# A change to a kernel

A Trainium2 kernel in raw Bass for eight cores. Each change is traced through the code before it is run; then its result is given, and at the end why.

## The inputs

From the reference program:

~~~python
kernel_name = 'mk_seq_preln_d1_jaxref_1024_8fc87c'
def setup_inputs(seed: int = 0):
    np.random.seed(seed)
    _w = jnp.asarray
    def _L0_attn_setup():
        import jax, jax.numpy as jnp
        import numpy as np
        import math
        N_HEADS, D_HEAD, D_MODEL = (16, 64, 1024)
        B, S = (4, 2048)
        NEG_MASK = -100000.0
        key = jax.random.key(seed)
        ks = jax.random.split(key, 9)
        bound = math.sqrt(6.0 / (D_MODEL + D_HEAD))
        def w(k):
            return jax.random.uniform(k, (N_HEADS, D_MODEL, D_HEAD), jnp.float32, -bound, bound)
        return {'x': jax.random.normal(ks[0], (B, S, D_MODEL), jnp.float32), 'Q_w': w(ks[1]), 'Q_b': jnp.zeros((N_HEADS, D_HEAD), jnp.float32), 'K_w': w(ks[2]), 'K_b': jnp.zeros((N_HEADS, D_HEAD), jnp.float32), 'V_w': w(ks[3]), 'V_b': jnp.zeros((N_HEADS, D_HEAD), jnp.float32), 'O_w': jax.random.uniform(ks[4], (N_HEADS, D_HEAD, D_MODEL), jnp.float32, -bound, bound), 'O_b': jnp.zeros((D_MODEL,), jnp.float32)}
    _L0_attn_in = _L0_attn_setup()
    def _L0_ffn_setup():
        import jax, jax.numpy as jnp
        import numpy as np
        B, S, D_MODEL, D_HIDDEN = (4, 2048, 1024, 4096)
        def act_quant(x):
            scale = 127.0 / jnp.clip(jnp.max(jnp.abs(x), axis=-1, keepdims=True), 1e-05)
            return jnp.clip(jnp.round(x * scale), -128, 127) / scale
        def weight_quant(w):
            scale = 1.0 / jnp.clip(jnp.mean(jnp.abs(w)), 1e-05)
            return jnp.clip(jnp.round(w * scale), -1, 1) / scale
        def bit_linear(x, w):
            xq = x + jax.lax.stop_gradient(act_quant(x) - x)
            wq = w + jax.lax.stop_gradient(weight_quant(w) - w)
            return jnp.einsum('bsd,hd->bsh', xq, wq)
        def depthwise_conv1d(x_bcl, w, b):
            y = jax.lax.conv_general_dilated(x_bcl, w, window_strides=(1,), padding=[(1, 1)], dimension_numbers=('NCH', 'OIH', 'NCH'), feature_group_count=x_bcl.shape[1])
            return y + b[None, :, None]
        key = jax.random.key(seed)
        ks = jax.random.split(key, 5)
        lim1 = 1.0 / np.sqrt(D_MODEL)
        lim2 = 1.0 / np.sqrt(D_HIDDEN)
        limc = 1.0 / np.sqrt(3.0)
        return {'x': jax.random.normal(ks[0], (B, S, D_MODEL), dtype=jnp.float32), 'w1': jax.random.uniform(ks[1], (D_HIDDEN, D_MODEL), jnp.float32, -lim1, lim1), 'conv_w': jax.random.uniform(ks[2], (D_HIDDEN, 1, 3), jnp.float32, -limc, limc), 'conv_b': jax.random.uniform(ks[3], (D_HIDDEN,), jnp.float32, -limc, limc), 'w2': jax.random.uniform(ks[4], (D_MODEL, D_HIDDEN), jnp.float32, -lim2, lim2)}
    _L0_ffn_in = _L0_ffn_setup()
    _d = {
        "L0_attn_x": _L0_attn_in["x"],
        "L0_attn_Q_w": _L0_attn_in["Q_w"],
        "L0_attn_Q_b": _L0_attn_in["Q_b"],
        "L0_attn_K_w": _L0_attn_in["K_w"],
        "L0_attn_K_b": _L0_attn_in["K_b"],
        "L0_attn_V_w": _L0_attn_in["V_w"],
        "L0_attn_V_b": _L0_attn_in["V_b"],
        "L0_attn_O_w": _L0_attn_in["O_w"],
        "L0_attn_O_b": _L0_attn_in["O_b"],
        "L0_ffn_w1": _L0_ffn_in["w1"],
        "L0_ffn_conv_w": _L0_ffn_in["conv_w"],
        "L0_ffn_conv_b": _L0_ffn_in["conv_b"],
        "L0_ffn_w2": _L0_ffn_in["w2"],
    }
    _x0 = _d["L0_attn_x"]
    _d["L0_attn_x"] = jax.random.normal(jax.random.fold_in(jax.random.key(seed), 1), (16, 2048, 1024), dtype=_x0.dtype)
    del _x0
    return _d
~~~

## The kernel

This version passes the check below. Parts that the changes do not touch are left out, as marked.

~~~python
import contextlib
import numpy as np
import concourse.bass as bass
import concourse.mybir as mybir
from concourse.bass_utils import run_bass_kernel_spmd
F32 = mybir.dt.float32
BF16 = mybir.dt.bfloat16
F16 = mybir.dt.float16
FP8 = mybir.dt.float8e4
AF = mybir.ActivationFunctionType
ALU = mybir.AluOpType
AX = mybir.AxisListType
# ... lines 13 to 25 left out
def plan_front(nseq, NP):
    NTL = nseq * NP
    NU = 4 * NTL
    NEVER = 1e9
    steps = [(t, hp, kc) for t in range(NTL) for hp in range(8) for kc in range(4 * (t % NP + 1))]
# ... lines 31 to 37 left out
    at = {}
# ... lines 39 to 41 left out
    for t in range(NTL):
        for u in range(4):
            if t >= 1:
                xf.append(("R", 4 * (t - 1) + u))
            if 4 * (t + 1) + u + 1 < NU:
                xf.append(("L", 4 * (t + 1) + u + 1))
    xf += [("R", 4 * (NTL - 1) + u) for u in range(4)]
    xf_slot = {what: k for k, what in enumerate(xf)}
    PIECES = dict(xT=1, K=8, Q=8, V=8, N=4, B=1, turn=1, O=9, xqT=1, OB=8, W=1)
    COST = dict(xT=0.6, K=0.225, Q=0.225, V=0.225, N=0.225, B=0.1, turn=0.35, O=0.225, xqT=0.75,
                OB=0.225, W=0.3)
    count = dict.fromkeys(PIECES, 0)
    HOP = 0.2
    def put(eng, item, dur, after=0.0):
        clock[eng] = max(clock[eng], after + HOP) + dur
        order[eng].append(item)
        return clock[eng]
    def when(time, fn):
        later.append((time, len(later) + 1e-3 * len(jobs), fn))
        later.sort(key=lambda e: e[0])
    def known(key, margin=HOP):
        return at.get(key, NEVER) + margin <= clock["pe"]
    def transfer(item, megabytes, after, margin, key=None):
        def start():
            clock["sp"] = max(clock["sp"], clock["pe"]) + 0.35
            clock["dma"] = max(clock["dma"], clock["sp"]) + megabytes / 0.17
            order["sp"].append(item)
            if key is not None:
                at[key] = clock["dma"] + 2.2
        when(after + margin, start)
    def load_rows(k, after):
        if k < len(xf):
            transfer(("xf", k), 0.524, max(after, 53.0) if k > XF_SLOTS else after, 0.8, ("xf", k))
    def rows_free(what, after):
        load_rows(xf_slot[what] + XF_SLOTS, after)
    def idle_piece():
        n = state["xm"]
        if n < NU and known(("rs1", n)) and (n == 0 or known(("xT", n - 1), 0.0)):
            state["xm"] += 1
            at["xm", n] = put("dve", ("xm", n), 0.85)
            rows_free(("L", n), at["xm", n])
            return True
        n = state["stats"]
        if n < min(NU, state["xm"] + 1) and known(("xf", xf_slot["L", n])):
            state["stats"] += 1
            end = put("dve", ("stats", n), 1.75)
            at["rs1", n] = put("pool", ("rs1", n), 1.0, end)
            return True
        n = state["quant"]
        if n < NU and known(("rs2", n)) and (n == 0 or known(("xqT", n - 1), 0.0)):
# ... lines 92 to 98 stand in the diff
            end = put("dve", (kind, i), 1.1 if kind == "min2" and i % 2 else 0.72)
            if kind == "min2" and i % 2:
                at["rs2", i // 2] = put("pool", ("rs2", i // 2), 1.0, end)
            return True
        w = state["ternb"]
        if w < TERN and known(("terna", w)):
            state["ternb"] += 1
            end = put("dve", ("ternb", w), 0.5)
            load_weight(SUMS + w + W_SLOTS, end)
            return True
        w = state["wsum"]
        if w < min(SUMS, state["pace"]) and known(("wl", w)):
            state["wsum"] += 1
            end = put("dve", ("wsum", w), 0.72)
            load_weight(w + W_SLOTS, end)
            return True
        return False
    def load_weight(w, after):
        if w < SUMS + TERN:
            transfer(("wload", w), 0.262, after, 0.8, ("wl", w))
    def idle_pool():
        w = state["terna"]
        if w < min(TERN, state["pace"] - SUMS) and known(("wl", SUMS + w)):
            state["terna"] += 1
            at["terna", w] = put("pool", ("terna", w), 1.55)
            return True
        return False
    def advance():
        while later and later[0][0] <= clock["pe"]:
            later.pop(0)[2]()
        while clock["dve"] <= clock["pe"] and idle_piece():
            pass
        while clock["pool"] <= clock["pe"] and idle_pool():
            pass
    def pe(item, dur, after=0.0):
        clock["pe"] = max(clock["pe"], after) + dur
        order["pe"].append(item)
        advance()
    def squares():
        while True:
            m = state["square"]
            if ("kq", m) not in at or m // 4 > state["ndone"]:
                return
            state["square"] = m + 1
            at["sq", m] = put("pool", ("sq", m), 1.06, at["kq", m])
    def finished(job, kind, n):
        t = clock["pe"]
        if kind == "xT":
            at["xT", n] = t
            at["xh", n] = put("dve", ("xh", n, job), 0.72, t)
        elif kind in "KQ":
            tile, oc = divmod(n, 8)
            eng = "dve" if (tile % NP == 0 and tile > 0) else "act"
            end = put(eng, (kind, n, job), 0.73, t)
            at["kq", 16 * tile + (8 if kind == "Q" else 0) + oc] = end
            when(end, squares)
        elif kind == "V":
            tile = n // 8
            put("act" if tile == 0 or tile % NP == 1 else "dve", ("V", n, job), 0.72, t)
        elif kind == "N":
            end = put("dve", ("N", n, job), 1.4 if n % 4 == 3 else 0.75, t)
            state["ndone"] = n + 1
            squares()
            if n % 4 == 3:
                def root():
                    end = put("pool", ("root", n // 4), 0.65)
                    when(end + HOP, diag)
                def diag():
                    at["dg", n // 4] = put("dve", ("bdiag", n // 4), 0.3)
                when(end + HOP, root)
        elif kind == "B":
            at["cb", n] = put("dve", ("cbias", n, job), 0.2, t)
        elif kind == "turn":
            at["tt", n] = put("dve", ("tt", n, job), 0.45, t)
        elif kind == "O":
            end = put("dve", ("x2", n, job), 0.72, t)
            at["O", n] = t
            halves.extend([("bn2", n), ("max2", n), ("min2", n)])
            if n % 2 == 1:
                rows_free(("R", n // 2), end)
                transfer(("x2", n // 2), 0.262, end, 0.5)
        elif kind == "xqT":
            at["xqT", n] = t
            end = put("dve", ("xqT", n, job), 0.75, t)
            if n % 2 == 1:
                transfer(("xq", n // 2), 0.524, end, 0.3)
        elif kind == "OB":
            at["OB", n] = put("dve", ("OB", n, job), 0.7, t)
# ... lines 187 to 189 left out
        elif kind == "W":
            put("dve", ("wscale", 0, job), 0.5, t)
    def ready(kind, n):
        if kind == "xT":
            return at.get(("xm", n), NEVER)
        if kind in "KQV":
# ... lines 196 to 200 left out
            if kind == "Q" and n >= Q_SLOTS:
                tp, hpp = divmod(n - Q_SLOTS, 8)
                if ("log", step_of[tp, hpp, 4 * (tp % NP) + 3]) not in at:
                    return NEVER
            if t >= NP and t % NP == 0:
# ... lines 206 to 218 left out
        if kind == "O":
            if ("OB", 1) not in at:
                return NEVER
            if n >= 4 and ("xq", n // 2 - 2) not in at:
# ... lines 223 to 225 left out
        if kind == "xqT":
            return at.get(("xq", n), NEVER)
# ... lines 228 to 234 left out
        kind, n = jobs[job]
# ... lines 236 to 242 left out
        for i, (kind, n) in enumerate(pend):
# ... lines 244 to 284 left out
    def attend(st):
# ... lines 286 to 290 left out
        if hp == 4 and kc == 4 * (t % NP):
            flush(lambda k, m: k == "V" and m < 8 * t + 8)
        cols = 8 if kc < 4 * (t % NP) else 8 - 2 * (kc - 4 * (t % NP))
        pe(("attend", st), 0.08 + 0.037 * cols)
        at["att", st] = clock["pe"]
        if kc == 4 * (t % NP) + 3:
            flush(lambda k, m: k == "turn" and m <= n - 2)
            at["av", n] = put("dve", ("norm", n), 1.0, clock["pe"])
            pend.insert(0, ("turn", n))
    def projections(q):
        return ([("N", 4 * q + i) for i in range(2)] + [("K", 8 * q + i) for i in range(8)]
                + [("B", q)] + [("N", 4 * q + i) for i in range(2, 4)]
                + [("Q", 8 * q + i) for i in range(8)] + [("V", 8 * q + i) for i in range(4 if q == NTL - 1 else 8)])
    heavy = [i for i, s in enumerate(steps) if 0 < s[0] < NP]
# ... lines 305 to 307 left out
    for t in range(-1, NTL):
        q = t + 1
        new = [("xT", 4 * q + u) for u in range(4)] if q < NTL and q != 1 else []
# ... lines 311 to 313 left out
        if t == NTL - 1:
            new = [("V", 8 * t + i) for i in range(4, 8)] + new
        if t == NP + 1:
# ... lines 317 to 319 left out
        if q < NTL and q != 1:
# ... lines 321 to 326 left out
        if t == NTL - 1:
            ahead_at = 4 * len(mine) // 8
        for j, st in enumerate(mine):
            hp, kc = steps[st][1:]
            o = max(0, kc - 4 * (t % NP))
            idle(exp_end.get(st - 2, 0.0) + 0.1)
            pe(("logits", st), 0.34 + (0.12 if kc >= 4 * (t % NP) else 0.0) - 0.07 * o)
            at["log", st] = clock["pe"]
            exp_end[st] = put("act", ("exp", st), (1.12, 0.91, 0.69, 0.48)[o],
                              max(clock["pe"], at["cb", t]))
            if t == NTL - 1 and j == ahead_at:
                transfer(("ahead", 0), 1.4, clock["pe"], 2.0)
# ... lines 339 to 343 left out
            if t == NTL - 1:
                state["pace"] = SUMS + TERN * (j + 1) // len(mine)
        if q < NTL:
            flush(lambda k, n: k == "O" or k in "KQ" and n < 8 * q + 8 or k == "N" and n < 4 * q + 4
                  or k == "B" and n <= q or k == "V" and n < 8 * q + (4 if q == NTL - 1 else 8))
    for st in range(len(steps) - LAG, len(steps)):
        attend(st)
    t = NTL - 1
    flush(lambda k, n: True)
    pend += [("xqT", 4 * t + u) for u in range(4)] + [("O", 8 * t + i) for i in range(8)]
    flush(lambda k, n: True)
    while later or halves or state["ternb"] < TERN:
        clock["pe"] += 0.2
        advance()
    return steps, jobs, order, xf, clock
def build_program(nseq, S):
    NP = S // 512
    NT = S // 128
    NCT = S // 512
    SP2 = S + 2
    XQ0 = 32
    nc = bass.Bass("TRN2", target_bir_lowering=False)
    t_x = nc.dram_tensor("x", [nseq, S, D], F32, kind="ExternalInput").ap()
    t_qw = nc.dram_tensor("qw", [128, 8192], F32, kind="ExternalInput").ap()
    t_kw = nc.dram_tensor("kw", [128, 8192], F32, kind="ExternalInput").ap()
    t_vw = nc.dram_tensor("vw", [128, 8192], F32, kind="ExternalInput").ap()
    t_ow = nc.dram_tensor("ow", [128, 8192], F32, kind="ExternalInput").ap()
    t_qb = nc.dram_tensor("qbias", [128, 8], F32, kind="ExternalInput").ap()
    t_kb = nc.dram_tensor("kbias", [128, 8], F32, kind="ExternalInput").ap()
    t_vb = nc.dram_tensor("vbias", [128, 8], F32, kind="ExternalInput").ap()
    t_ob = nc.dram_tensor("obias", [D], F32, kind="ExternalInput").ap()
    t_w1 = nc.dram_tensor("w1", [32, 128, D], F32, kind="ExternalInput").ap()
    t_cw = nc.dram_tensor("cw", [128, 96], F32, kind="ExternalInput").ap()
    t_cb = nc.dram_tensor("cb", [128, 32], F32, kind="ExternalInput").ap()
    t_w2 = nc.dram_tensor("w2", [32, 128, D], F32, kind="ExternalInput").ap()
    t_idb = nc.dram_tensor("ident_bf", [128, 128], BF16, kind="ExternalInput").ap()
    t_idh = nc.dram_tensor("ident_h", [128, 128], F16, kind="ExternalInput").ap()
    t_idf = nc.dram_tensor("ident_f32", [128, 128], F32, kind="ExternalInput").ap()
    t_id8 = nc.dram_tensor("ident_8", [8, 8], F32, kind="ExternalInput").ap()
    t_tri = nc.dram_tensor("trimask", [128, 128], BF16, kind="ExternalInput").ap()
    t_o8 = nc.dram_tensor("ones8s", [8, 128, 8], BF16, kind="ExternalInput").ap()
    t_out = nc.dram_tensor("out", [nseq, S, D], F32, kind="ExternalOutput").ap()
    t_x2s = nc.dram_tensor("x2_s", [nseq, S, D], BF16, kind="Internal").ap()
    t_xqs = nc.dram_tensor("xq_s", [nseq, 128, 8, S + 2 * XQ0], BF16, kind="Internal").ap()
    t_g1s = nc.dram_tensor("g1_s", [nseq, SP2], F32, kind="Internal").ap()
    es = contextlib.ExitStack()
    sem = lambda n: es.enter_context(nc.semaphore(n))
    sb = lambda n, shape, dt: es.enter_context(nc.sbuf_tensor(n, shape, dt))
    ident_bf = sb("c_idb", [128, 128], BF16)
    ones_sq = sb("c_oq", [128, 128], F32)
    mw = sb("c_mw", [128, 2], F32)
    sw = sb("c_sw", [128, 2], F32)
# ... lines 396 to 401 stand in the diff
    xhat = hold_c[:, :]
    held = hold_c[:, :].bitcast(F32)
    G1t, cw_t, cb_t, ident_f32 = held[:, 0:1028], held[:, 1028:1124], held[:, 1124:1156], held[:, 1156:1284]
    xt_loaded = (sem("xt_loaded0"), sem("xt_loaded1"))
    g1_loaded = (sem("g1_loaded0"), sem("g1_loaded1"))
    fc_loaded = sem("fc_loaded")
    steps, jobs, order, xf_order, _ = plan_front(nseq, NP)
    NU = nseq * NT
    es_a = contextlib.ExitStack()
    fa = lambda n, shape, dt: es_a.enter_context(nc.sbuf_tensor(n, shape, dt))
    OW = fa("a_ow", [128, 8192], BF16)
    K_sb = fa("a_k", [128, 8 * S], BF16)
    V_sb = fa("a_v", [128, NT * NH * 65], BF16)
    Q_sb = fa("a_q", [128, Q_SLOTS * 512], BF16)
    ptil = fa("a_pt", [128, 4 * 1024], BF16)
    atok = fa("a_at", [128, 2 * 512], BF16)
    attT = fa("a_tt", [128, TT_SLOTS * 512], BF16)
    xf = fa("a_xf", [128, XF_SLOTS * D], F32)
    xm = fa("a_xm", [128, D], BF16)
    x2 = fa("a_x2", [128, 2 * D], BF16)
    xq16 = fa("a_xq", [128, D], F16)
    xqT = fa("a_xt", [128, 8 * 256], BF16)
    sq = fa("a_sq", [128, 4 * 512], BF16)
    wst = fa("a_ws", [128, W_SLOTS * 512], F32)
    ob_bc = fa("a_ob", [128, D], BF16)
    ident_h = fa("a_idh", [128, 128], F16)
    trimask = fa("a_tri", [128, 128], BF16)
    ones8s = fa("a_o8", [128, 64], BF16)
    ones_b = fa("a_1b", [1, 128], BF16)
    id8 = fa("a_id8", [8, 8], F32)
    dg8 = fa("a_dg8", [8, 8], F32)
    qb_t = fa("a_qb", [128, 8], F32)
    kb_t = fa("a_kb", [128, 8], F32)
    vb_f = fa("a_vbf", [128, 8], F32)
    vb_t = fa("a_vb", [128, 8], BF16)
    Cb = fa("a_cb", [128, 16], F32)
    zrec = fa("a_zr", [128, 8], F32)
    nm = fa("a_nm", [8, 16], F32)
    bn1 = fa("a_bn1", [128, 24], F32)
    mv1 = fa("a_mv1", [128, 4], F32)
    ve1 = fa("a_ve1", [128, 2], F32)
    rs1 = fa("a_rs1", [128, 2], F32)
    bn2 = fa("a_bn2", [128, 24], F32)
    mv2 = fa("a_mv2", [128, 4], F32)
# ... lines 446 to 452 stand in the diff
    wsum = fa("a_wsm", [128, 130], F32)
    Lps = es_a.enter_context(nc.psum_tensor("a_lp", [128, 2048], F32))
    AVps = es_a.enter_context(nc.psum_tensor("a_av", [128, 1024], F32))
    Fps = es_a.enter_context(nc.psum_tensor("a_fp", [128, 1024], F32))
    ident_loaded = sem("ident_loaded")
    const_loaded = sem("const_loaded")
    w_loaded = [[sem(f"w_loaded_{n}{q}") for q in range(4)] for n in "kvqo"]
    ob_loaded = sem("ob_loaded")
    xf_loaded = [sem(f"xf_loaded{i}") for i in range(XF_SLOTS)]
    ws_loaded = [sem(f"ws_loaded{i}") for i in range(W_SLOTS)]
    consts_set = sem("consts_set")
    pads_set = sem("pads_set")
    vb_ready = sem("vb_ready")
    st1_ready = sem("st1_ready")
    ve1_ready = sem("ve1_ready")
    rs1_ready = sem("rs1_ready")
    xm_ready = sem("xm_ready")
    xT_ps = sem("xT_ps")
    xh_ready = sem("xh_ready")
    k_ps = sem("k_ps")
    k_out = sem("k_out")
    q_ps = sem("q_ps")
    q_out = sem("q_out")
    v_ps = sem("v_ps")
    v_out = sem("v_out")
    sq_ready = sem("sq_ready")
    n_ps = sem("n_ps")
    n_out = sem("n_out")
    bnd_sq = sem("bnd_sq")
    bnd_rt = sem("bnd_rt")
    bnd_dg = sem("bnd_dg")
    b_ps = sem("b_ps")
    cb_ready = sem("cb_ready")
    log_ps = sem("log_ps")
    pt_ready = sem("pt_ready")
    av_ps = sem("av_ps")
    zrec_done = sem("zrec_done")
    av_out = sem("av_out")
    tt_ps = sem("tt_ps")
    tt_ready = sem("tt_ready")
    o_ps = sem("o_ps")
    x2_ready = sem("x2_ready")
    st2_ready = sem("st2_ready")
    rs2_ready = sem("rs2_ready")
    xq_ready = sem("xq_ready")
    xqT_ps = sem("xqT_ps")
    xqT_out = sem("xqT_out")
    ob_ps = sem("ob_ps")
    ob_ready = sem("ob_ready")
    wsum_done = sem("wsum_done")
    wtot = sem("wtot")
    w_ps = sem("w_ps")
    wscale = sem("wscale")
    tern_clip = sem("tern_clip")
    tern_done = sem("tern_done")
    x2_spilled = [sem(f"x2_spilled{i}") for i in range(2)]
    xq_spilled = sem("xq_spilled")
    g1_spilled = sem("g1_spilled")
    pad_stored = sem("pad_stored")
    xf_slot = {what: k for k, what in enumerate(xf_order)}
    def bank_of(job):
        return Fps[:, (job % 2) * 512:(job % 2 + 1) * 512]
    def bank_bf(job):
        return bank_of(job).bitcast(BF16)
    def eviction_of(job):
        kind, n = jobs[job]
        done = dict(xT=xh_ready, K=k_out, Q=q_out, V=v_out, N=n_out, B=cb_ready, turn=tt_ready,
                    O=x2_ready, xqT=xqT_out, OB=ob_ready, W=wscale)[kind]
        return done, n + 1
    def wait_xf(engine, what):
        k = xf_slot[what]
        engine.wait_ge(xf_loaded[k % XF_SLOTS], 16 * (k // XF_SLOTS + 1))
    def xf_at(what):
        k = xf_slot[what] % XF_SLOTS
        return k * D
    def q_at(t, hp):
        return (8 * t + hp) % Q_SLOTS * 512
    def w_unit(w):
        src = t_w1 if w < 64 else t_w2
        return src[w % 64 // 2, :, (w % 2) * 512:(w % 2 + 1) * 512]
    with nc.Block() as block:
        @block.sync
        def _(sync):
            def load_xf(k):
                kind, n = xf_order[k]
                if k == XF_SLOTS + 1:
                    sync.wait_ge(w_loaded[1][3], 16)
                if k >= XF_SLOTS:
                    before, m = xf_order[k - XF_SLOTS]
                    if before == "L":
                        sync.wait_ge(xm_ready, m + 1)
                    else:
                        sync.wait_ge(x2_ready, 2 * m + 2)
                s, u = divmod(n, NT)
                sync.dma_start(out=xf[:, (k % XF_SLOTS) * D:(k % XF_SLOTS + 1) * D],
                               in_=t_x[s, u * 128:(u + 1) * 128, :]).then_inc(xf_loaded[k % XF_SLOTS], 16)
            def load_weight(w):
                b = w % W_SLOTS
                if w < W_SLOTS:
                    sync.wait_ge(ob_ready, 2)
                elif w < SUMS + W_SLOTS:
                    sync.wait_ge(wsum_done, w - W_SLOTS + 1)
                else:
                    sync.wait_ge(tern_done, w - SUMS - W_SLOTS + 1)
                sync.dma_start(out=wst[:, b * 512:(b + 1) * 512],
                               in_=w_unit(w % SUMS)).then_inc(ws_loaded[b], 16)
            def load_ahead():
                sync.wait_ge(k_ps, 8 * nseq * NP)
                sync.wait_ge(q_ps, 8 * nseq * NP)
                sync.wait_ge(v_ps, 8 * nseq * NP)
                sync.dma_start(out=cw_t, in_=t_cw[:, :]).then_inc(fc_loaded, 16)
                sync.dma_start(out=cb_t, in_=t_cb[:, :]).then_inc(fc_loaded, 16)
                sync.dma_start(out=ident_f32, in_=t_idf[:, :]).then_inc(fc_loaded, 16)
                sync.wait_ge(pad_stored, 16 * 3 * nseq)
                sync.wait_ge(xq_spilled, 16 * 3)
                sync.dma_start(out=xqt[:, 0:4112].rearrange("p (c t) -> p c t", c=8),
                               in_=t_xqs[0, :, :, XQ0 - 1:XQ0 + 513]).then_inc(xt_loaded[0], 16)
                sync.wait_ge(g1_spilled, 16 * 2)
                sync.dma_start(out=G1t[:, 0:514],
                               in_=t_g1s[0:1, 0:514].broadcast_to([128, 514])).then_inc(g1_loaded[0], 16)
            def spill_x2(n):
                s, u = divmod(n, NT)
                sync.wait_ge(x2_ready, 2 * n + 2)
                sync.dma_start(out=t_x2s[s, u * 128:(u + 1) * 128, :],
                               in_=x2[:, (n % 2) * D:(n % 2 + 1) * D]).then_inc(x2_spilled[n % 2], 16)
            def spill_xq(pair):
                s, v = divmod(pair, NT // 2)
# ... lines 580 to 591 stand in the diff
                sync.wait_ge(pads_set, 1)
                for s in range(nseq):
                    for col in (XQ0 - 1, XQ0 + S):
                        sync.dma_start(out=t_xqs[s, :, :, col:col + 1], in_=zpad[:, :, None],
                                       allow_slow_non_contiguous=True).then_inc(pad_stored, 16)
                    sync.dma_start(out=bass.AP(t_g1s.tensor, s * SP2, [[1, 1], [SP2 - 1, 2]]),
                                   in_=zpadf[0:1, 0:2],
                                   allow_slow_non_contiguous=True).then_inc(pad_stored, 16)
            sync.dma_start(out=ident_bf[:, :], in_=t_idb[:, :]).then_inc(ident_loaded, 16)
            for k in range(XF_SLOTS):
                load_xf(k)
            for item in order["sp"]:
                kind, n = item
                if kind == "xf" and n >= XF_SLOTS:
                    load_xf(n)
                    if n == XF_SLOTS:
                        output_bias()
                elif kind == "wload":
                    if n == 0:
                        pads()
                    load_weight(n)
                elif kind == "ahead":
                    load_ahead()
                elif kind == "x2":
# ... lines 616 to 627 stand in the diff
            def logits(st):
                t, hp, kc = steps[st]
                p = t % NP
                Lp = Lps[:, (st % 2) * 1024:(st % 2 + 1) * 1024]
                o = max(0, (kc - 4 * p) * 128)
                qo = q_at(t, hp)
                if st >= 2:
                    pe.wait_ge(pt_ready, st - 1)
                if kc == 0:
                    pe.wait_ge(q_out, 8 * t + hp + 1)
                    pe.wait_ge(k_out, 8 * t + hp + 1)
                for hh in range(2):
                    h = pe.matmul(Lp[:, hh * 512 + o:(hh + 1) * 512],
                                  K_sb[64 * hh:64 * hh + 64, hp * S + kc * 128:hp * S + (kc + 1) * 128],
                                  Q_sb[64 * hh:64 * hh + 64, qo + o:qo + 512],
                                  start=True, stop=True, tile_position=(64 * hh, 0))
                if kc >= 4 * p:
                    if st == 0:
                        pe.wait_ge(consts_set, 1)
                    for hh in range(2):
                        h = pe.matmul(Lp[:, hh * 512 + o:hh * 512 + o + 128],
                                      trimask[:, :], ident_bf[:, :],
                                      start=False, stop=True, skip_group_check=True)
                h.then_inc(log_ps, 1)
            def attend(st):
                t, hp, kc = steps[st]
                p = t % NP
                pb = (st % 4) * 1024
                n = 8 * t + hp
                pe.wait_ge(pt_ready, st + 1)
                if kc == 0 and n >= 1:
                    pe.wait_ge(av_out, n)
                if hp % 4 == 0 and kc >= 4 * p:
                    pe.wait_ge(v_out, 8 * t + hp + kc - 4 * p + 1)
                for hh in range(2):
                    for qs in range(max(0, kc - 4 * p), 4):
                        vo = (kc * NH + 2 * hp + hh) * 65
                        h = pe.matmul(AVps[:, hh * 512 + qs * 65:hh * 512 + qs * 65 + 65],
                                      ptil[:, pb + hh * 512 + qs * 128:pb + hh * 512 + (qs + 1) * 128],
                                      V_sb[:, vo:vo + 65],
                                      start=(kc == 0 and qs == 0), stop=(kc == 4 * p + qs),
                                      skip_group_check=True)
                if kc == 4 * p + 3:
                    h.then_inc(av_ps, 1)
            def turn_x(job, n):
                bank = bank_bf(job)
                pe.wait_ge(xm_ready, n + 1)
                if n == 0:
# ... lines 676 to 740 left out
            def turn_xq(job, n):
                bank = bank_of(job).bitcast(F16)
                pe.wait_ge(xq_ready, n + 1)
# ... lines 744 to 776 left out
                    keys_queries(job, n, piece, KW, w_loaded[0], k_ps)
                elif kind == "Q":
                    keys_queries(job, n, piece, QW, w_loaded[2], q_ps)
                elif kind == "V":
                    values(job, n, piece)
                elif kind == "N":
                    lengths(job, n, piece)
                elif kind == "B":
                    spread_bound(job, n)
                elif kind == "turn":
                    turn_att(job, n)
                elif kind == "O" and piece == 8:
                    add_bias(job, n)
                elif kind == "O":
                    project(job, n, piece)
                elif kind == "xqT":
                    turn_xq(job, n)
                elif kind == "OB":
                    output_bias(job, n, piece)
                elif kind == "W":
                    weight_totals(job)
        @block.scalar
        def _(act):
            def exponent(st):
                t, hp, kc = steps[st]
                o = max(0, (kc - 4 * (t % NP)) * 128)
                if hp == 0 and kc == 0:
                    act.wait_ge(cb_ready, t + 1)
                act.wait_ge(log_ps, st + 1)
                act.activation(
                    ptil[:, (st % 4) * 1024:(st % 4 + 1) * 1024].rearrange(
                        "p (h q) -> p h q", h=2)[:, :, o:512],
                    Lps[:, (st % 2) * 1024:(st % 2 + 1) * 1024].rearrange(
                        "p (h q) -> p h q", h=2)[:, :, o:512],
                    AF.Exp, scale=0.125, bias=Cb[:, (t % 2) * 8 + hp:(t % 2) * 8 + hp + 1]).then_inc(pt_ready, 1)
            def keys_out(n, job):
                t, oc = divmod(n, 8)
                act.wait_ge(k_ps, n + 1)
                act.activation(K_sb[:, oc * S + (t % NP) * 512:oc * S + (t % NP + 1) * 512], bank_of(job),
                               AF.Identity, bias=kb_t[:, oc:oc + 1]).then_inc(k_out, 1)
            def queries_out(n, job):
                t, oc = divmod(n, 8)
                act.wait_ge(q_ps, n + 1)
                act.activation(Q_sb[:, q_at(t, oc):q_at(t, oc) + 512], bank_of(job),
                               AF.Identity, bias=qb_t[:, oc:oc + 1]).then_inc(q_out, 1)
            def values_out(n, job):
                t, r = divmod(n, 8)
                half, u = divmod(r, 4)
                act.wait_ge(v_ps, n + 1)
# ... lines 826 to 831 stand in the diff
            act.dma_start(out=ident_h[:, :], in_=t_idh[:, :]).then_inc(const_loaded, 16)
            act.dma_start(out=id8[:, :], in_=t_id8[:, :]).then_inc(const_loaded, 16)
            act.dma_start(out=qb_t[:, :], in_=t_qb[:, :]).then_inc(const_loaded, 16)
            act.dma_start(out=kb_t[:, :], in_=t_kb[:, :]).then_inc(const_loaded, 16)
            act.dma_start(out=vb_f[:, :], in_=t_vb[:, :]).then_inc(const_loaded, 16)
            act.wait_ge(const_loaded, 112)
            for item in order["act"]:
                if item[0] == "exp":
                    exponent(item[1])
                elif item[0] == "K":
                    keys_out(*item[1:])
                elif item[0] == "Q":
# ... lines 844 to 849 stand in the diff
            def row_scale(n):
                b = n % 2
                gp.wait_ge(st1_ready, n + 1)
                gp.tensor_tensor(ve1[:, b:b + 1], mv1[:, 2 * b + 1:2 * b + 2], pw[:, 1:2],
                                 ALU.add).then_inc(ve1_ready, 1)
                gp.wait_ge(ve1_ready, n + 1)
                gp.tensor_tensor(rs1[:, b:b + 1], ve1[:, b:b + 1], pw[:, 0:1], ALU.pow).then_inc(rs1_ready, 1)
            def row_scale2(n):
                b = n % 2
                gp.wait_ge(st2_ready, n + 1)
                gp.tensor_tensor(ve2[:, b:b + 1], mv2[:, 2 * b + 1:2 * b + 2], pw[:, 1:2], ALU.add)
                gp.drain()
                gp.tensor_tensor(rs2[:, b:b + 1], ve2[:, b:b + 1], pw[:, 0:1], ALU.pow).then_inc(rs2_ready, 1)
            def square(m):
                t, r = divmod(m, 16)
                w, oc = divmod(r, 8)
                if w == 0:
                    gp.wait_ge(k_out, 8 * t + oc + 1)
                    src = K_sb[:, oc * S + (t % NP) * 512:oc * S + (t % NP + 1) * 512]
                else:
                    gp.wait_ge(q_out, 8 * t + oc + 1)
                    src = Q_sb[:, q_at(t, oc):q_at(t, oc) + 512]
                if m >= 4:
                    gp.wait_ge(n_ps, m // 4)
                gp.tensor_tensor(sq[:, (m % 4) * 512:(m % 4 + 1) * 512], src, src,
                                 ALU.mult).then_inc(sq_ready, 1)
            def root(t):
                gp.wait_ge(bnd_sq, t + 1)
                gp.tensor_tensor(nm[:, 13:14], nm[:, 12:13], pw[0:8, 2:3], ALU.pow).then_inc(bnd_rt, 1)
            def ternary_clip(w):
                b = (SUMS + w) % W_SLOTS
                st = wst[:, b * 512:(b + 1) * 512]
                gp.wait_ge(ws_loaded[b], 16 * ((SUMS + w) // W_SLOTS + 1))
                if w == 0:
                    gp.wait_ge(wscale, 1)
                gp.tensor_scalar(st, st, sw[:, 0:1], MAGIC, ALU.mult, ALU.add)
                gp.drain()
                gp.tensor_scalar(st, st, MAGIC + 1.0, MAGIC - 1.0, ALU.min, ALU.max).then_inc(tern_clip, 1)
            gp.memset(pw[:, 0:1], -0.5)
            gp.memset(pw[:, 1:2], EPS)
            gp.memset(pw[:, 2:3], 0.5)
            gp.memset(zpadf[:, :], 0.0)
            gp.memset(zpad[:, :], 0.0).then_inc(pads_set, 1)
            gp.drain()
            gp.wait_ge(const_loaded, 112)
            for i, W, t_w in ((0, KW, t_kw), (2, QW, t_qw), (1, VW, t_vw)):
                for q in range(4):
                    gp.dma_start(out=W[:, q * 2048:(q + 1) * 2048],
# ... lines 898 to 914 left out
        def _(ve):
# ... lines 916 to 936 left out
            def keys_out(n, job):
                t, oc = divmod(n, 8)
                ve.wait_ge(k_ps, n + 1)
                ve.tensor_scalar(K_sb[:, oc * S + (t % NP) * 512:oc * S + (t % NP + 1) * 512], bank_of(job),
# ... lines 941 to 946 left out
            def values_out(n, job):
# ... lines 948 to 950 left out
                ve.tensor_copy(V_sb.rearrange("p (kt h e) -> p kt h e", kt=NT, h=NH)
                               [:, (t % NP) * 4 + u, 8 * half:8 * half + 8, 0:64],
                               bank_of(job).rearrange("p (h d) -> p h d", h=8)).then_inc(v_out, 1)
            def lengths_out(n, job):
                t, g = divmod(n, 4)
                p = t % NP
# ... lines 957 to 991 left out
            def add_x(i, job):
# ... lines 993 to 997 left out
                if n >= 2 and half == 0:
                    ve.wait_ge(x2_spilled[n % 2], 16 * (n // 2))
                    ve.wait_ge(xq_ready, n - 1)
# ... lines 1001 to 1021 left out
            def quantise(n):
# ... lines 1023 to 1036 left out
                ve.tensor_scalar(g1col[:, n:n + 1], c(6), 1.0 / 127.0, None, ALU.mult)
# ... lines 1038 to 1044 left out
                ve.tensor_scalar(xq16[:, :], x2[:, b * D:(b + 1) * D], c(8), c(9),
                                 ALU.mult, ALU.subtract).then_inc(xq_ready, 1)
# ... lines 1047 to 1072 left out
            def ternary_out(w):
                b = (SUMS + w) % W_SLOTS
                ve.wait_ge(tern_clip, w + 1)
                if w == 0:
                    ve.wait_ge(q_ps, 8 * nseq * NP)
                    ve.wait_ge(k_ps, 8 * nseq * NP)
# ... lines 1079 to 1136 left out
    NTL = nseq * NCT
    NG = NTL * 32
# ... lines 1139 to 1171 left out
    w1_ps = sem("w1_ps")
    h_ready = sem("h_ready")
    dg_ready = sem("dg_ready")
    conv_ps = sem("conv_ps")
    silu_out = sem("silu_out")
    tap_mid = sem("tap_mid")
    tap_two = sem("tap_two")
    tap_sum = sem("tap_sum")
    abs_out = sem("abs_out")
    mx_acc = sem("mx_acc")
    mx_ready = sem("mx_ready")
    mx_ps = sem("mx_ps")
    mx_used = sem("mx_used")
    s2_diag = sem("s2_diag")
    s2_ps = sem("s2_ps")
    s2_ready = sem("s2_ready")
    hs_ready = sem("hs_ready")
    hq_ready = sem("hq_ready")
    w2_ps = sem("w2_ps")
    fin_done = sem("fin_done")
    out_stored = (sem("out_stored0"), sem("out_stored1"))
    def place(G):
        if G < 32 and G % 4 >= 2:
            return ops, (G % 2) * 1024
        return hps, (G % 2) * 1024
    def off(C):
        return C >= OFF_FROM and C % 32 in OFF_HC
    off_before = [0]
    for C in range(NG):
        off_before.append(off_before[-1] + off(C))
    def on_before(C):
        return C - off_before[C]
    def tap(C):
        return taps[:, off_before[C] % 2 * 512:off_before[C] % 2 * 512 + 512]
    with nc.Block() as block:
        @block.sync
        def _(sync):
            def load_unit(u):
                if u >= 4:
                    sync.wait_ge(wu_ready, u - 3)
                sync.dma_start(out=wst[:, (u % 4) * 1024:(u % 4 + 1) * 1024],
                               in_=t_w2[u]).then_inc(wu_loaded[u % 4], 16)
            def load_tile(T):
                s, t = divmod(T, NCT)
                b = T % 2
                if T >= 2:
                    sync.wait_ge(w1_ps, 32 * (T - 1))
                    sync.wait_ge(h_ready, 32 * (T - 1))
# ... lines 1220 to 1225 stand in the diff
                        g1_loaded[b], 16)
            def load_x2(P):
                T, half = divmod(P, 2)
                s, t = divmod(T, NCT)
                if P >= 2:
                    sync.wait_ge(fin_done, 4 * (P - 1))
                for vv in range(2):
                    k = 2 * (P % 2) + vv
                    u = 4 * t + 2 * half + vv
                    sync.dma_start(out=x2t[:, k * D:(k + 1) * D],
                                   in_=t_x2s[s, u * 128:(u + 1) * 128, :]).then_inc(x2_loaded[k], 16)
            def store_out(P):
                T, half = divmod(P, 2)
                s, t = divmod(T, NCT)
                for vv in range(2):
                    u = 4 * t + 2 * half + vv
                    sync.wait_ge(fin_done, 4 * P + 2 * vv + 2)
                    sync.dma_start(out=t_out[s, u * 128:(u + 1) * 128, :],
                                   in_=obuf[:, vv * D:(vv + 1) * D]).then_inc(out_stored[vv], 16)
            for u in range(4):
                load_unit(u)
            for G in range(NG + LAG + 18):
                T, hc = divmod(G, 32)
                for u in w2_units_of(G):
                    if u + 4 < 32:
                        load_unit(u + 4)
                if hc == 5 and T + 1 < NTL:
                    load_tile(T + 1)
                P = (G - 46) // 16
                if G >= 46 and (G - 46) % 16 == 0 and P < 2 * NTL:
                    load_x2(P)
                P = (G - 54) // 16
                if G >= 54 and (G - 54) % 16 == 0 and P < 2 * NTL:
                    store_out(P)
            sync.wait_ge(out_stored[0], 32 * NTL)
            sync.wait_ge(out_stored[1], 32 * NTL)
        @block.tensor
        def _(pe):
            def w1_chunk(G):
                T, hc = divmod(G, 32)
                bank, po = place(G)
                xo = (T % 2) * 4112
                if hc == 0:
                    pe.wait_ge(xt_loaded[T % 2], 16 * (T // 2 + 1))
                if G >= 34 and off(G - 2):
                    pe.wait_ge(h_ready, G - 1)
                elif G >= 34:
                    pe.wait_ge(silu_out, G - 1)
# ... lines 1274 to 1336 left out
            for G in range(NG + LAG):
# ... lines 1338 to 1342 left out
                if hc == 2 and 1 <= T <= NTL:
                    max_turn(T - 1, (G - 1) % 2)
                if hc == 3 and 1 <= T <= NTL:
# ... lines 1346 to 1411 left out
        def _(ve):
# ... lines 1413 to 1515 left out
            for G in range(NG + LAG + 1):
                T, hc = divmod(G, 32)
                P = (G - 54) // 16
                if G >= 54 and (G - 54) % 16 == 0 and P < 2 * NTL:
# ... lines 1520 to 1525 left out
                quant = T >= 1 and 5 <= hc < 21 and T <= NTL
# ... lines 1527 to 1530 left out
                if hc == 1 and 1 <= T <= NTL:
                    max_join(T - 1)
                if hc == 2 and 1 <= T <= NTL:
                    scale_cols(T - 1, (G - 1) % 2)
                if hc == 3 and 1 <= T <= NTL:
# ... lines 1536 to 1545 left out
def _get_nc(nseq, S):
    key = (nseq, S)
    if key not in _CACHE:
        _CACHE[key] = build_program(nseq, S)
    return _CACHE[key]
def kernel(L0_attn_x, L0_attn_Q_w, L0_attn_Q_b, L0_attn_K_w, L0_attn_K_b,
# ... lines 1552 to 1555 left out
    B, S, _ = x.shape
    ncores = 8
    nseq = B // ncores
    nc = _get_nc(nseq, S)
# ... lines 1560 to 1590 left out
    for i in range(ncores):
        m = dict(common)
        m["x"] = np.ascontiguousarray(x[i * nseq:(i + 1) * nseq])
# ... lines 1594 to 1598 left out
~~~

## The check

Each version is built for the chip and then run in the instruction-level simulator with its race detector on. The run must end, and the outputs must be finite and agree with the reference within bounds. A version can fail by a data race, a semaphore race, a deadlock, NaN or inf, wrong values, a read of memory that it has not written, or a refusal by the build. The simulator fills memory that was never written with NaN and refuses most reads of bytes that still belong to an earlier tile. The race detector takes semaphore waits and drains, with what follows from them, as order. Queue order serves between TensorE's matmuls and transposes, except in the row-tile case below; on another engine it does not order a compute instruction's write after an earlier compute instruction's read, whatever the distance. It also counts as data races, when nothing orders them, two engines on one PSUM bank and 32-partition quadrant, reads included; two matmuls from different row tiles of one tiling mode into one bank and quadrant; and two Pool instructions in which different Q7 cores both read or both write the same 16 partitions, the cores being counted from each operand's start partition. A wait on an engine's compute instruction covers its earlier compute instructions. Most reads of SBUF or PSUM bytes last written under another tensor's name are refused, padding included.

## Change 1, to the kernel above

~~~diff
--- before.py
+++ after.py
@@ -92,7 +92,7 @@
             state["quant"] += 1
             at["xq", n] = put("dve", ("quant", n), 2.4)
             if n % 4 == 3:
-                transfer(("g1", n // 4), 0.05, at["xq", n], 1.0)
+                when(at["xq", n] + 4.0, lambda: put("act", ("g1", n // 4), 0.4))
             return True
         if halves:
             kind, i = halves.pop(0)
@@ -396,6 +396,7 @@
     hold_w = sb("h_w", [128, 16384], BF16)
     hold_x = sb("h_x", [128, 8224], BF16)
     hold_c = sb("h_c", [128, 4096], BF16)
+    g1col = sb("a_g1", [128, nseq * S // 128], F32)
     QW, KW, VW = hold_w[:, 0:8192], hold_w[:, 8192:16384], hold_x[:, 0:8192]
     w1q = hold_w[:, :].bitcast(FP8)
     xqt = hold_x[:, :]
@@ -446,7 +447,6 @@
     ve2 = fa("a_ve2", [128, 2], F32)
     rs2 = fa("a_rs2", [128, 2], F32)
     qc = fa("a_qc", [128, 20], F32)
-    g1col = fa("a_g1", [128, NU], F32)
     pw = fa("a_pw", [128, 3], F32)
     zpad = fa("a_zp", [128, 8], BF16)
     zpadf = fa("a_zpf", [1, 2], F32)
@@ -580,12 +580,6 @@
                 sync.wait_ge(xqT_out, 2 * pair + 2)
                 sync.dma_start(out=t_xqs[s, :, :, XQ0 + v * 256:XQ0 + (v + 1) * 256],
                                in_=xqT.rearrange("p (c t) -> p c t", c=8)).then_inc(xq_spilled, 16)
-            def spill_g1(T):
-                s, t = divmod(T, NP)
-                sync.wait_ge(xq_ready, 4 * T + 4)
-                sync.dma_start(out=t_g1s[s, 1 + 512 * t:1 + 512 * (t + 1)].rearrange("(u p) -> p u", p=128),
-                               in_=g1col[:, 4 * T:4 * T + 4],
-                               allow_slow_non_contiguous=True).then_inc(g1_spilled, 16)
             def output_bias():
                 sync.dma_start(out=wst[:, 0:D], in_=t_ob[None, :].broadcast_to([128, D])).then_inc(ob_loaded, 16)
             def pads():
@@ -616,12 +610,9 @@
                     spill_x2(n)
                 elif kind == "xq":
                     spill_xq(n)
-                elif kind == "g1":
-                    spill_g1(n)
             for i in range(2):
                 sync.wait_ge(x2_spilled[i], 16 * (NU // 2))
             sync.wait_ge(xq_spilled, 16 * (NU // 2))
-            sync.wait_ge(g1_spilled, 16 * nseq * NP)
             sync.wait_ge(pad_stored, 16 * 3 * nseq)
         @block.tensor
         def _(pe):
@@ -826,6 +817,12 @@
                 act.copy(V_sb.rearrange("p (kt h e) -> p kt h e", kt=NT, h=NH)
                          [:, (t % NP) * 4 + u, 8 * half:8 * half + 8, 0:64],
                          bank_of(job).rearrange("p (h d) -> p h d", h=8)).then_inc(v_out, 1)
+            def spill_g1(T):
+                s, t = divmod(T, NP)
+                act.wait_ge(xq_ready, 4 * T + 4)
+                act.dma_start(out=t_g1s[s, 1 + 512 * t:1 + 512 * (t + 1)].rearrange("(u p) -> p u", p=128),
+                               in_=g1col[:, 4 * T:4 * T + 4],
+                               allow_slow_non_contiguous=True).then_inc(g1_spilled, 16)
             act.dma_start(out=trimask[:, :], in_=t_tri[:, :]).then_inc(const_loaded, 16)
             act.dma_start(out=ones8s.rearrange("p (hp j) -> p hp j", hp=8),
                            in_=t_o8.rearrange("hp p j -> p hp j")).then_inc(const_loaded, 16)
@@ -844,6 +841,8 @@
                     queries_out(*item[1:])
                 elif item[0] == "V":
                     values_out(*item[1:])
+                elif item[0] == "g1":
+                    spill_g1(item[1])
             act.drain()
         @block.gpsimd
         def _(gp):
@@ -1220,6 +1219,7 @@
                 sync.dma_start(
                     out=xqt[:, b * 4112:(b + 1) * 4112].rearrange("p (c t) -> p c t", c=8),
                     in_=t_xqs[s, :, :, XQ0 - 1 + t * 512:XQ0 + 513 + t * 512]).then_inc(xt_loaded[b], 16)
+                sync.wait_ge(g1_spilled, 16 * min(T + 2, NTL))
                 sync.dma_start(
                     out=G1t[:, b * 514:(b + 1) * 514],
                     in_=t_g1s[s:s + 1, t * 512:t * 512 + 514].broadcast_to([128, 514])).then_inc(
~~~

### Trace

1. The diff, hunk by hunk.
 - `plan_front`: after every fourth `quant`, the planned SP transfer `("g1", n // 4)` becomes an ACT item of 0.4 placed 4.0 after `at["xq", n]`.
 - `g1col`: allocated through `sb` as `[128, nseq * S // 128]` F32, next to `hold_c`; the `fa` allocation is deleted.
 - SP: `spill_g1`, its dispatch branch and the closing `sync.wait_ge(g1_spilled, 16 * nseq * NP)` are deleted.
 - ACT: an equal `spill_g1` issued by `act.dma_start`, plus the dispatch branch.
 - Second block, `load_tile`: new `sync.wait_ge(g1_spilled, 16 * min(T + 2, NTL))` before the G1t load.

2. Sizes. B is 16 over 8 cores, so nseq = 2, S = 2048, NP = NCT = 4, NTL = 8, NU = 32. `nseq * S // 128` is 32, equal to NU. g1col takes 128 bytes per partition. The first front's total does not move; the second front carries 128 bytes more. Its total cannot be formed, as its allocations are left out, and the growth is small.

3. The lambda: does it read a stale `n`? `n` is a local of `idle_piece`; after `when(...)` comes `return True`, so that call never rebinds it to `state["stats"]` or anything else. For n = 3, 7, ..., 31 the items are 0 to 7. The closing loop runs `while later or halves or ...`, and the lambda stands in `later`, so the eighth is put as well. Every `xqT` job needs `at["xq", n]`, so the final flush places all 32 quants first. Eight ACT items result, in ascending order, since quants ascend on one DVE clock.

4. Can ACT hang on `act.wait_ge(xq_ready, 4 * T + 4)`? For T = 0 it needs quant 3, T = 4 needs 20, T = 7 needs 32. Each `quant` gives one increment on `xq16`. The item is appended only after quant 4T+3 is already in DVE's order, and its planned time is 4.0 after that quant's end. For a cycle, quant 4T+3 would need an ACT item standing after the spill, such as a later `exp`. The printed planner places a quant once `rs2` is known, which follows the O job, its `x2`, `bn2` and `min2`, all placed earlier; O in turn rests on `tt` and `exp` items placed earlier still. ACT thus waits only for work whose own ACT ancestors precede it. Some `ready` and `flush` lines are left out, but the new edge always points back to an already placed DVE item, so no cycle appears.

5. SP after the removal. It loses one wait on `xq_ready` per tile, so it can only run freer. `load_ahead` still has `sync.wait_ge(g1_spilled, 16 * 2)`; the two spills now come from ACT. The ahead item is put halfway through the last tile, long after quants 3 and 7, and spills 0 and 1 depend on nothing that follows the ahead load. That wait is met.

6. Does the wait on `xq_ready` cover the column written? `ve.tensor_scalar(g1col[:, n:n + 1], c(6), ...)` comes before the `tensor_scalar` into `xq16` with `.then_inc(xq_ready, 1)`, and a wait on an engine's compute instruction covers its earlier compute instructions. For T = 0 the DMA reads columns 0 to 3; for T = 7, columns 28 to 31. No column is written twice, so a slow DMA has no later writer to meet.

7. The end of the first front no longer waits for `g1_spilled`. `act.drain()` says nothing about a DMA's landing, so spill 7 may still read `g1col` when the second front begins. Could a second-front tensor be laid over those bytes? The tensor now belongs to `es`, with the persistent `hold_*` tensors, so closing `es_a` does not free it. The late read stays on live bytes under its own name. The deleted `fa` line left no second owner.

8. The DRAM side. `load_tile(T)` reads `t_g1s[s, 512t : 512t + 514]`. Spill T writes 1 + 512t up to 512t + 512. The read therefore touches the last element of spill T-1, all of spill T, and the first element of spill T+1.
 - T = 1: reads 512 to 1025; spills 0, 1, 2; wait 48.
 - T = 3: reads 1536 to 2049; spills 2, 3 and the pad column 2049; wait 80 is more than needed.
 - T = 4: new sequence, pad column 0, spills 4 and 5; wait 96.
 - T = 6 and T = 7: wait 128, all eight.
 Tile 0 reads 0 to 513 under the wait for 32. The pads are covered by the kept `pad_stored` waits. Nothing read lies beyond the counted spills.

9. The shared count. `g1_spilled` gathers eight DMAs, and the Trainium skill's page on DMA warns that with two in flight on one semaphore a later DMA's early engines may fill an earlier one's count. Could the wait for 48 be met by pieces of spill 3? On hardware that warning applies in principle when several are in flight. The spill items stand at the pace of attention tiles, and all of them are issued by one queue, ACT. The base kernel's `load_ahead` already waits for 32 on this count with later spills issued unfenced from one queue, and the check accepts that shape; the change keeps a single issuing engine. In the second block SP has no intervening wait from ACT, yet the semaphore shape is the same. A small doubt remains about the detector's view, but no different set of issuers is introduced. At the end, 128 has been awaited, so no spill is outstanding.

10. Legality. `act.dma_start` is used already for constants. The skill's DMA page puts plain loads and stores from ACT on the hardware path, and this transfer is F32 to F32 without cast or accumulation. `allow_slow_non_contiguous=True` travels with it. Each spill is 4 x 128 four-byte runs, far under the per-engine descriptor limit. The pattern `(u p) -> p u` is on the DRAM side, and the SBUF side keeps partitions in dim 0.

11. Weighing. The riskiest access is the SP load of `G1t` in the second block after the full wait is gone; it is closed by `sync.wait_ge(g1_spilled, 16 * min(T + 2, NTL))`, whose count matches the spills read. The late source read is closed by the `sb` allocation. No fault emerges from the printed lines, so the forecast is a pass, with residual doubt over the shared count and the unseen second-front space.

Verdict before the run: it passes the check (chance of passing: 85 in 100).

### Result

The version failed with a semaphore race.

~~~text
SemaphoreRace: SP (I-580) waits for semaphore $179 g1_spilled >= 32, which can be met by Activation (I-12556) (incremented it to 16), Activation (I-12731) (incremented it to 32) and also by Activation (I-13318) (incremented it to 80), Activation (I-13493) (incremented it to 96): on hardware the wait may pass after either.
~~~

## Trying a fix

The message says that SP's wait for `g1_spilled` >= 32, in `load_ahead`, can be met by Activation's spills 0 and 1 (to 16 and 32) and also by spills 4 and 5 (to 80 and 96). `spill_g1` waits only for `xq_ready`; nothing orders the increments of spills 4 and 5 after the wait or after the counted ones.  Step 9 raised this and dismissed it; moving the issue to `act.dma_start` set it off. The new `load_tile` wait has the same slip: at 48, spills 3 to 7 are uncounted and may be in flight. A repair needs counts that no other spill can fill. Spills 0 and 1 on their own semaphore make 32 a full total; the other six make 96. Fencing on ACT would hold its exponents for DMAs.

~~~diff
--- before.py
+++ after.py
@@ -508,5 +508,5 @@
     x2_spilled = [sem(f"x2_spilled{i}") for i in range(2)]
     xq_spilled = sem("xq_spilled")
-    g1_spilled = sem("g1_spilled")
+    g1_spilled = (sem("g1_spilled0"), sem("g1_spilled1"))
     pad_stored = sem("pad_stored")
     xf_slot = {what: k for k, what in enumerate(xf_order)}
@@ -568,5 +568,5 @@
                 sync.dma_start(out=xqt[:, 0:4112].rearrange("p (c t) -> p c t", c=8),
                                in_=t_xqs[0, :, :, XQ0 - 1:XQ0 + 513]).then_inc(xt_loaded[0], 16)
-                sync.wait_ge(g1_spilled, 16 * 2)
+                sync.wait_ge(g1_spilled[0], 16 * 2)
                 sync.dma_start(out=G1t[:, 0:514],
                                in_=t_g1s[0:1, 0:514].broadcast_to([128, 514])).then_inc(g1_loaded[0], 16)
@@ -823,5 +823,5 @@
                 act.dma_start(out=t_g1s[s, 1 + 512 * t:1 + 512 * (t + 1)].rearrange("(u p) -> p u", p=128),
                                in_=g1col[:, 4 * T:4 * T + 4],
-                               allow_slow_non_contiguous=True).then_inc(g1_spilled, 16)
+                               allow_slow_non_contiguous=True).then_inc(g1_spilled[min(T // 2, 1)], 16)
             act.dma_start(out=trimask[:, :], in_=t_tri[:, :]).then_inc(const_loaded, 16)
             act.dma_start(out=ones8s.rearrange("p (hp j) -> p hp j", hp=8),
@@ -1220,5 +1220,5 @@
                     out=xqt[:, b * 4112:(b + 1) * 4112].rearrange("p (c t) -> p c t", c=8),
                     in_=t_xqs[s, :, :, XQ0 - 1 + t * 512:XQ0 + 513 + t * 512]).then_inc(xt_loaded[b], 16)
-                sync.wait_ge(g1_spilled, 16 * min(T + 2, NTL))
+                sync.wait_ge(g1_spilled[1], 16 * (NTL - 2))
                 sync.dma_start(
                     out=G1t[:, b * 514:(b + 1) * 514],
~~~

Spills 0 and 1 give the first semaphore exactly 32, and spills 2 to 7 give the second exactly 96, so neither wait has an uncounted increment. Every `load_tile`'s `G1t` load follows both waits on SP. All eight spills are issued in the first block, so 96 is always reached. One more semaphore is used, beside number 179. Residual risk lies in left-out uses of `g1_spilled` or a second fault that the race hid; both look small. Chance of passing: 88 in 100.

The patched version passed the check.

The run confirms that, with both counts waited in full, the race is gone and no second fault shows; the patched version was not run on a chip. It cures the fault with more order than needed: `load_tile(1)` reads spills 0 to 2 but waits for all eight, giving up the per-tile wait. No run tested the `load_tile` hunk alone. That left-out lines use `g1_spilled` nowhere else was a guess.

## Why change 1 failed

A partial wait is safe when each uncounted increment is ordered after the wait or after the counted ones. Before the change that order likely came, through left-out writers, from waits such as `ve.wait_ge(x2_spilled[n % 2], 16 * (n // 2))` on later SP DMAs; ACT has no such following DMA. A chip could be harmed: by the Trainium skill's DMA page early engine completions can fill an earlier count, so `G1t` could load stale `t_g1s`.

The trace in hindsight. Step 9 raised the right question and closed it wrongly. Its "no different set of issuers is introduced" is false: the issuer changes from SP to ACT. It cited the warning, then relied on "the check accepts that shape; the change keeps a single issuing engine". One queue alone does not order the increments of two spills, and the base spills were called "unfenced" without tracing the waits that follow SP's other DMAs. Reading `spill_g1` on ACT shows only `act.wait_ge(xq_ready, 4 * T + 4)` before each issue, with no landing of the previous spill behind it.

Step 8 is sound on ranges but treats a count of 16 per spill as naming which spills landed. Step 5's "That wait is met" settles only that it ends. Step 11 repeats the count argument. Step 7's source lifetime holds: `g1col` stays allocated in the patched version, which passed.

To carry over. When DMAs sharing one semaphore move to another issuing engine, trace again what orders each uncounted increment; a partial wait such as 32 of 128 needs every one of them ordered after the wait or after the counted increments. Where that order is missing, a semaphore whose full total is the awaited count is one repair.
